# A change to a kernel

A Trainium2 kernel in Tile. Each change is traced through the code before it is run; then its result is given, and at the end why.

## The inputs

The reference program's inputs, by name, type and shape:

~~~text
x: float32 [2, 1024, 256]
ctx_1024: float32 [2, 77, 256]
L0_attn_Wq: float32 [256, 1024]
L0_attn_Wk: float32 [256, 1024]
L0_attn_Wv: float32 [256, 1024]
L0_attn_Wo: float32 [1024, 256]
L0_attn_W_feat: float32 [64, 128]
L0_xattn_Wq: float32 [256, 256]
L0_xattn_Wk: float32 [256, 256]
L0_xattn_Wv: float32 [256, 256]
L0_xattn_lambda_q1: float32 [8]
L0_xattn_lambda_q2: float32 [8]
L0_xattn_lambda_k1: float32 [8]
L0_xattn_lambda_k2: float32 [8]
L0_ffn_gate_w: float32 [16, 256]
L0_ffn_e_bias: float32 [16]
L0_ffn_gate_proj: float32 [16, 128, 256]
L0_ffn_up_proj: float32 [16, 128, 256]
L0_ffn_down_proj: float32 [16, 256, 128]
L0_ffn_shared_gate_w: float32 [128, 256]
L0_ffn_shared_up_w: float32 [128, 256]
L0_ffn_shared_down_w: float32 [256, 128]
~~~

## The kernel

This version passes the check below. Parts that the changes do not touch are left out, as marked.

~~~python
import math
from contextlib import ExitStack
import concourse.bass as bass
import concourse.tile as tile
from concourse import mybir
from concourse.bass import ts
from concourse.masks import make_identity
from concourse._compat import with_exitstack
FP = mybir.dt.float32
FR = mybir.dt.float32r
BF = mybir.dt.bfloat16
HP = mybir.dt.float16
I32 = mybir.dt.int32
U32 = mybir.dt.uint32
AF = mybir.ActivationFunctionType
ALU = mybir.AluOpType
# ... lines 17 to 27 stand in the diff
QP = 2
EPS_DEN = 1e-6
NCTX = 77
XH, XHALF, XDH = 16, 8, 16
LAMBDA_INIT = 0.8
NSTK, SR, SH = 8, 32, 4
VCH = -(-XH // 2 * NCTX // P)
VLAST = XH // 2 * NCTX - (VCH - 1) * P
XU = 2
# ... lines 37 to 44 stand in the diff
NTAB = SH + VCH * VHD + P + 2 * TMAX
FMAX = 3.4028234663852886e38
def bc(ap, shape):
    return ap.to_broadcast(shape)
def halves(h):
    return slice(h * HD, (h + 1) * HD), slice((1 - h) * HD, (2 - h) * HD)
@with_exitstack
def decoder_layer(
    ctx: ExitStack,
    tc: tile.TileContext,
    x, xT, ctxT,
    a_wq, a_wk, a_wv, a_wo, a_wf,
    x_wqT, x_wkT, x_wvT, lq1, lq2, lk1, lk2,
    gate_wT, e_bias, guT, downT, sgT, suT, sdT,
    tables,
    out,
):
    nc = tc.nc
    PSUM = bass.MemoryType.PSUM
    const = ctx.enter_context(tc.tile_pool(name="const", bufs=1))
    psum = ctx.enter_context(tc.tile_pool(name="psum", bufs=2, space=PSUM))
# ... lines 66 to 79 stand in the diff
    nc.gpsimd.memset(causal, 1.0)
    nc.gpsimd.affine_select(
        out=causal, in_=causal, pattern=[[1, P]], compare_op=ALU.is_ge,
        fill=0.0, base=0, channel_multiplier=-1,
    )
    lnf = const.tile([P, 1], FP, name="lnf")
    nc.gpsimd.memset(lnf, -0.5 * math.log(NF))
    mhalf = const.tile([P, NT], FP, name="mhalf")
    nc.gpsimd.memset(mhalf, -0.5)
    before = const.tile([P, NE, NE], FP, name="before")
    nc.gpsimd.memset(before, 1.0)
    nc.gpsimd.affine_select(
        out=before, in_=before, pattern=[[1, NE], [-1, NE]], compare_op=ALU.is_gt,
        fill=0.0, base=0, channel_multiplier=0,
    )
    tab = const.tile([P, NTAB], FP, name="tab")
    nc.sync.dma_start(out=tab, in_=tables)
    own = tab[:, 0:SH]
    vown = tab[:, SH : SH + VCH * VHD].rearrange("p (c h) -> p c h", h=VHD)
    at = SH + VCH * VHD
# ... lines 100 to 111 left out
    bias = const.tile([P, NE], FP, name="bias")
# ... lines 113 to 127 left out
    def layernorm(xb, n, who):
        mv = stats.tile([P, n, 2], FP, tag=f"mv{who}", name="mv")
        for t in range(n):
            st = stats.tile([P, 6], FP, tag=f"st{who}", name="st")
            nc.vector.bn_stats(st, xb[:, t, :])
            nc.vector.bn_aggr(mv[:, t, :], st)
        ve = stats.tile([P, n], FP, tag=f"ve{who}", name="ve")
        nc.vector.tensor_scalar(ve, mv[:, :, 1], LN_EPS, None, ALU.add)
        rstd = stats.tile([P, n], FP, tag=f"rstd{who}", name="rstd")
        nc.gpsimd.tensor_tensor(rstd, ve, mhalf[:, 0:n], ALU.pow)
        shift = stats.tile([P, n], FP, tag=f"shift{who}", name="shift")
        nc.vector.scalar_tensor_tensor(
            shift, mv[:, :, 0], -1.0, rstd, ALU.mult, ALU.mult
        )
        for t in range(n):
            nc.scalar.activation(
                xb[:, t, :], xb[:, t, :], AF.Identity,
                scale=rstd[:, t : t + 1], bias=shift[:, t : t + 1],
            )
    stats = ctx.enter_context(tc.tile_pool(name="st", bufs=2))
    w2 = ctx.enter_context(tc.tile_pool(name="w2", bufs=1))
    pb = ctx.enter_context(tc.tile_pool(name="pb", bufs=2))
    dram = ctx.enter_context(
        tc.tile_pool(name="dram", bufs=1, space=bass.MemoryType.DRAM)
    )
    p1 = ExitStack()
# ... lines 154 to 159 stand in the diff
    wf = []
    for h in range(2):
        mine, other = halves(h)
        w = w1.tile([P, NF], FP, name=f"wf{h}")
# ... lines 164 to 197 stand in the diff
                mm3(pv[:, cc, :], [
                    ((xTb[0][:, kc, ts(c, P)], xTb[1][:, kc, ts(c, P)]),
                     (wvh[0][:, kc, :], wvh[1][:, kc, :])) for kc in range(KC)
                ])
            nc.scalar.copy(
# ... lines 203 to 260 stand in the diff
                    else:
                        nc.vector.tensor_tensor(Sn, pS, S, ALU.add)
                    state[pr] = Sn
                for h in range(2):
                    nc.tensor.matmul(
                        pn[:, cc, h, :], ats[h][:, c, :], vx[:, c, 2 * hp + h, :],
                        start=True, stop=(S is None),
                    )
                    if S is not None:
                        nc.tensor.matmul(
                            pn[:, cc, h, :], qps[h][:, ts(c, P)], S[:, h, :],
                            start=False, stop=True,
                        )
            den = stats.tile([P, 2, 2], FP, tag="den", name="den")
            nc.vector.tensor_scalar(den, pn[:, :, :, HD], EPS_DEN, None, ALU.add)
            rec = stats.tile([P, 2, 2], FP, tag="rec", name="rec")
            nc.vector.reciprocal(rec, den)
            nc.vector.tensor_tensor(
                y[:, ts(c2, 2), :].rearrange("p c (h d) -> p c h d", h=2),
                pn[:, :, :, 0:HD],
                bc(rec.unsqueeze(3), [P, 2, 2, HD]),
# ... lines 282 to 300 stand in the diff
                mm3(po[:, tt, :], [
                    ((yTh[:, hp, ts(t, P)], yTl[:, hp, ts(t, P)]),
                     (woh[0][:, hp, :], woh[1][:, hp, :]))
                    for hp in range(QP)
                ])
            nc.vector.tensor_tensor(
# ... lines 307 to 313 stand in the diff
        def first_part(i, pr):
            if pr == 0:
                made["x"] = load_xT(i)
                load_x(i)
            wqk = [
                load_w(w, ALL, ts(pr, P), [P, KC, P], f"w{nm}", f"w{nm}{pr}", 2)
# ... lines 320 to 360 stand in the diff
    def load2(src, n, name):
        t = w2.tile([P, KC, n], FP, name=name)
        nc.sync.dma_start(out=t, in_=src.rearrange("(kc p) n -> p kc n", p=P))
        return t
    def cross_weights():
        xwq = w2.tile([P, KC, D], FP, name="xwq")
        nc.sync.dma_start(out=xwq, in_=x_wqT.rearrange("(kc p) n -> p kc n", p=P))
        lprod = w2.tile([P, 2, XHALF], FP, name="lprod")
        nc.vector.tensor_tensor(lprod, lam4[:, 0:2, :], lam4[:, 2:4, :], ALU.mult)
        lsum = w2.tile([P, 2], FP, name="lsum")
        nc.vector.tensor_reduce(lsum, lprod, AX.X, ALU.add)
        lexp = w2.tile([P, 2], FP, name="lexp")
        nc.scalar.activation(lexp, lsum, AF.Exp)
        nlam = w2.tile([P, 1], FP, name="nlam")
        nc.vector.tensor_scalar(
            nlam, lexp[:, 1:2], lexp[:, 0:1], LAMBDA_INIT, ALU.subtract, ALU.subtract
        )
        return xwq, nlam
    def context(b):
        cT = pb.tile([P, KC, NCTX], FP, tag="cT", name="cT", bufs=1)
# ... lines 381 to 386 stand in the diff
            for kc in range(KC):
                nc.tensor.matmul(
# ... lines 389 to 394 stand in the diff
        nc.sync.dma_start(
            out=kdr.rearrange("s g p n -> p (s g) n"),
            in_=kq.rearrange("p s g n -> p (s g) n"),
        )
        kst = pb.tile([P, NSTK, NCTX], FP, tag="e", name="kst")
        for j in range(4):
            nc.sync.dma_start(
                out=kst[ts(j, SR), :, :],
                in_=kdr[j % 2].rearrange("g (m r) n -> r (g m) n", r=SR),
            )
        kd = w2.tile([P, NSTK, SH, NCTX], FR, tag="kd", name=f"kd{b}")
        for s in range(NSTK):
            nc.gpsimd.tensor_tensor(
                kd[:, s], bc(kst[:, s, :].unsqueeze(1), [P, SH, NCTX]),
                bc(own.unsqueeze(2), [P, SH, NCTX]), ALU.mult,
# ... lines 410 to 413 left out
        for kc in range(KC):
# ... lines 415 to 417 left out
        vc = pb.tile([NCTX, D], FP, tag="t2", name="vc")
# ... lines 419 to 433 left out
            out=vf[0:VLAST, :, VCH - 1, :], in_=vdr[:, n:, :].rearrange("g p d -> p g d")
        )
        vbd = w2.tile([P, 2, VCH, VHD, XDH], FP, tag="vbd", name=f"vbd{b}")
        for g in range(2):
            for p, c in ((P, slice(0, VCH - 1)), (VLAST, slice(VCH - 1, VCH))):
                nn = c.stop - c.start
                nc.vector.tensor_tensor(
                    vbd[0:p, g, c],
                    bc(vf[0:p, g, c, :].unsqueeze(2), [p, nn, VHD, XDH]),
# ... lines 443 to 449 stand in the diff
        for kc in range(KC):
            for t in range(XU):
                nc.tensor.transpose(pt[:, kc, t, :], xb[:, t, ts(kc, P)], ident)
        nc.scalar.copy(xT_, pt.rearrange("p k t n -> p k (t n)"))
        return xT_
    def mm(out, terms):
# ... lines 456 to 468 stand in the diff
        nc.sync.dma_start(
            out=qdr.rearrange("s g p n -> p (s g) n"),
            in_=qx.rearrange("p s g n -> p (s g) n"),
        )
        qst = pb.tile([P, NSTK, n], FR, tag="qst", name="qst", bufs=2)
        for j in range(4):
            nc.gpsimd.dma_start(
                out=qst[ts(j, SR), :, :],
# ... lines 477 to 499 stand in the diff
        c = stats.tile([P, XH // 2], FP, tag="xc", name="xc")
        nc.vector.scalar_tensor_tensor(
            c, r2[:, :, 1], nlam, den.rearrange("p (h s) -> p h s", s=2)[:, :, 0],
            ALU.mult, ALU.mult,
        )
        e2 = e.rearrange("p (h s) n -> p h s n", s=2)
        d = pb.tile([P, XH // 2, NCTX], FP, tag="d", name="d")
        n = XH // 4
        for h in range(n):
            nc.vector.scalar_tensor_tensor(
                d[:, h, :], e2[:, h, 1, :], c[:, h : h + 1], e2[:, h, 0, :],
                ALU.mult, ALU.add,
            )
        nc.gpsimd.tensor_tensor(
            d[:, n:], e2[:, n:, 1, :], bc(c[:, n:].unsqueeze(2), [P, XH // 2 - n, NCTX]),
            ALU.mult,
        )
        nc.gpsimd.tensor_tensor(d[:, n:], d[:, n:], e2[:, n:, 0, :], ALU.add)
        return d.rearrange("p h n -> p (h n)"), r2[:, :, 0]
    def cross_out(i, t, g, d, r, vbd):
        parts = []
        for c0, c1 in ((0, 4), (4, VCH)):
            pd = ps([P, 4, P], "pd")
            dT = pb.tile([P, 4, P], FP, tag="t2", name="dT")
            rows = P if c1 < VCH else VLAST
# ... lines 525 to 530 left out
        po = ps([P, XH // 2 * XDH], "pxo")
        for c, rows, dTc in parts:
# ... lines 533 to 544 left out
        xb = xs[i][:, t, ts(g, XH // 2 * XDH)]
        nc.vector.tensor_tensor(xb, o.rearrange("p h d -> p (h d)"), xb, ALU.add)
    def moe_weights(pool):
# ... lines 548 to 550 left out
        for kc in range(KC):
            nc.sync.dma_start(out=sh[:, kc, 0:INTER], in_=sgT[ts(kc, P), :])
            nc.sync.dma_start(out=sh[:, kc, INTER:D], in_=suT[ts(kc, P), :])
        nc.sync.dma_start(out=sh[:, KC, :], in_=sdT)
        return gw, sh
    def rank(val, n, tag):
        other = bc(val.unsqueeze(2), [P, XU, n, n])
        mine = bc(val.unsqueeze(3), [P, XU, n, n])
        eq = pb.tile([P, XU, n, n], FP, tag="t2", name="eq")
        gt = pb.tile([P, XU, n, n], FP, tag="t2", name="gt")
        nc.vector.tensor_tensor(eq, other, mine, ALU.is_equal)
        nc.vector.tensor_tensor(
            eq, eq, bc(before[:, 0:n, 0:n].unsqueeze(1), [P, XU, n, n]), ALU.mult
        )
        nc.vector.tensor_tensor(gt, other, mine, ALU.is_gt)
        nc.vector.tensor_tensor(gt, gt, eq, ALU.add)
        rk = stats.tile([P, XU, n], FP, tag=tag, name=tag)
        nc.vector.tensor_reduce(rk, gt, AX.X, ALU.add)
# ... lines 569 to 575 stand in the diff
            nc.sync.dma_start(
                out=batch["x2"][ts(at // XU, XU * P), :].rearrange("(t p) d -> p t d", p=P),
                in_=xb,
            )
            x2 = transposed(xb, "x2")
            pl = ps([P, XU, NE], "pl")
            for t in range(XU):
                mm(pl[:, t, :], [(x2[:, kc, ts(t, P)], gw[:, kc, :]) for kc in range(KC)])
            made["x2"], made["pl"] = x2, pl
        def ranks():
            pl = made["pl"]
            sc = stats.tile([P, XU, NE], FP, tag="sc", name="sc")
            nc.scalar.activation(sc, pl, AF.Exp, scale=-1.0)
            nc.vector.tensor_scalar(sc, sc, 1.0, None, ALU.add)
            nc.vector.reciprocal(sc, sc)
            v = stats.tile([P, XU, NE], FP, tag="v", name="v")
            nc.vector.tensor_tensor(v, sc, bc(bias.unsqueeze(1), [P, XU, NE]), ALU.add)
            NTG = XU * NG
            vp = v.rearrange("p t (g a b) -> p (t g) a b", g=NG, b=2)
            mm = stats.tile([P, NTG, 2, 2], FP, tag="mm", name="mm")
# ... lines 596 to 631 left out
        def shared_expert():
            x2 = made["x2"]
            n = XU * P
            pg = ps([P, 2, n], "pgs")
            for g in range(2):
                mm(pg[:, g, :], [(shared[:, kc, ts(g, P)], x2[:, kc, :])
                                 for kc in range(KC)])
            hid = gated(pg[:, 0, :], pg[:, 1, :], pb, "s", [P, n])
            po = ps([P, XU, D], "pso")
            for t in range(XU):
                mm(po[:, t, :], [(hid[:, ts(t, P)], shared[:, KC, :])])
            nc.vector.scalar_tensor_tensor(xb, po, 0.5, xb, ALU.mult, ALU.add)
        return [logits, shared_expert, ranks]
    def gated(g, u, pool, tag, shape, bufs=1):
        th = pool.tile(shape, FP, tag=f"{tag}th", name=f"{tag}th", bufs=bufs)
        nc.scalar.activation(th, g, AF.Tanh, scale=0.5)
        nc.vector.scalar_tensor_tensor(th, th, 1.0, g, ALU.add, ALU.mult)
# ... lines 649 to 658 stand in the diff
            "rank": pb.tile([P, n, NE], FP, tag=f"brank{b}", name="brank", bufs=1),
            "sel": pb.tile([P, n, NE], BF, tag=f"bsel{b}", name="bsel", bufs=1),
        }
    def dispatch(batch):
        sel, erk = batch["sel"], batch["rank"]
        n, slots = batch["n"], batch["slots"]
        pc = ps([P, n + 1, NE], "pc")
        nc.tensor.matmul(
            pc[:, 0:n, :], tri, sel, start=True, stop=False, skip_group_check=True
# ... lines 668 to 678 left out
        cmp = pb.tile([P, NE, n], FP, tag="t2", name="dcmp")
# ... lines 680 to 683 left out
        nt = stats.tile([P, NE], FP, tag="nt", name="nt")
        nc.vector.tensor_reduce(nt, cmp, AX.X, ALU.add)
        bf = pb.tile([P, NE, NE], FP, tag="t2", name="dbf")
        nc.vector.tensor_tensor(
            bf, before, bc(nt.unsqueeze(1), [P, NE, NE]), ALU.mult
        )
        t0 = stats.tile([P, NE], FP, tag="t0", name="t0")
        nc.vector.tensor_reduce(t0, bf, AX.X, ALU.add)
        t1 = stats.tile([P, NE], FP, tag="t1", name="t1")
        nc.vector.tensor_tensor(t1, t0, nt, ALU.add)
        ec = pb.tile([1, slots, NE], FP, tag="e", name="dec")
        nc.vector.tensor_tensor(
            ec, bc(t1[0:1].unsqueeze(1), [1, slots, NE]),
            bc(col[0:1, 0:slots].unsqueeze(2), [1, slots, NE]), ALU.is_le,
        )
        ef = stats.tile([1, slots], FP, tag="ef", name="ef")
# ... lines 700 to 706 stand in the diff
        nc.vector.tensor_scalar(t0, t0, float(P), None, ALU.mult)
        nc.vector.tensor_tensor(
            pos, pc[:, 0:n, :], bc(t0.unsqueeze(1), [P, n, NE]), ALU.add
        )
        oh = pb.tile([P, n, NE], FP, tag="doh", name="doh", bufs=1)
        pw = pb.tile([P, n, NE], FP, tag="dpw", name="dpw", bufs=1)
        slot = pb.tile([P, TOP_K, n], FP, tag="dslot", name="dslot", bufs=1)
        wk = pb.tile([P, TOP_K, n], FP, tag="dwk", name="dwk")
        for k in range(TOP_K):
            nc.vector.tensor_scalar(oh, erk, float(k), None, ALU.is_equal)
            for src, dst in ((pos, slot), (batch["w"], wk)):
                nc.vector.tensor_tensor(pw, oh, src, ALU.mult)
                nc.vector.tensor_reduce(dst[:, k, :], pw, AX.X, ALU.add)
        batch["wk"] = wk
        si = pb.tile([P, TOP_K, n], I32, tag="dsi", name="dsi")
# ... lines 722 to 731 left out
        pt = ps([P, slots], "ptok")
        for k in range(TOP_K):
            for t0_ in range(0, n, NT):
# ... lines 735 to 741 left out
                nc.vector.tensor_tensor(
                    om, bc(col[:, 0:slots].unsqueeze(1), [P, NT, slots]),
                    bc(sf[:, k, tt].unsqueeze(2), [P, NT, slots]), ALU.is_equal,
                )
                nc.gpsimd.tensor_tensor(
                    om, om, bc(tok[:, tt].unsqueeze(2), [P, NT, slots]), ALU.mult
                )
                for t in range(NT):
                    nc.tensor.matmul(
                        pt, oj[:, t, :], om[:, t, :],
                        start=(k + t0_ + t == 0),
                        stop=(k == TOP_K - 1 and t0_ + t == n - 1),
                    )
        ti = pb.tile([P, slots], I32, tag="dti", name="dti")
        nc.vector.tensor_copy(ti, pt)
# ... lines 757 to 765 stand in the diff
                nc.gpsimd.indirect_dma_start(
                    out=yk, out_offset=None, in_=batch["y"],
                    in_offset=bass.IndirectOffsetOnAxis(
                        ap=batch["slot"].bitcast(U32)[:, k, t : t + 1], axis=0
                    ),
                )
                nc.vector.scalar_tensor_tensor(
                    xb[:, 0, :], yk, batch["wk"][:, k, t : t + 1], xb[:, 0, :],
# ... lines 774 to 792 stand in the diff
            lag = 1
            for n in range(20):
                for j, u in enumerate(unit):
                    if n >= j * lag and next(u, None) is not None:
                        yield
        def stages(u):
            weigh(u, 0)
            yield True
            for n in range(1, 1 + 2 * XU):
                weigh(u, n)
                if len(waiting[u]) > 1:
                    waiting[u].pop(0)()
                yield True
            waiting[u].pop(0)()
            yield True
# ... lines 808 to 817 stand in the diff
                nc.gpsimd.indirect_dma_start(
                    out=xg[:, j, :], out_offset=None, in_=batch["x2"],
                    in_offset=bass.IndirectOffsetOnAxis(
                        ap=batch["token"].bitcast(U32)[:, 2 * s + j : 2 * s + j + 1],
                        axis=0,
                    ),
                )
            xgs[s] = xg
        def turn(s):
            xg = xgs.pop(s)
            px = ps([P, 2, KC, P], "pxg")
            for j in range(2):
                for kc in range(KC):
# ... lines 831 to 870 stand in the diff
                out=batch["y"][ts(s, 2 * P), :].rearrange("(j p) d -> p j d", p=P), in_=y
# ... lines 872 to 885 stand in the diff
            dispatch(groups[b])
            moe.append(experts(groups[b]))
            moe.append(combine(groups[b]))
            yield
    def step(work, due):
        while due >= 1 and work:
            if next(work[0], work) is work:
                work.pop(0)
            else:
                due -= 1
        return due if work else 0.0
    made, moe, side = {}, [], []
    main = attention()
    due = 0.0
    for i in range(NBLK):
        if i == 1:
            xwq, nlam = cross_weights()
            gw, shared = moe_weights(w2)
            groups = [new_group(b) for b in range(len(GROUPS))]
# ... lines 905 to 924 stand in the diff
_LAM = [f"L0_xattn_lambda_{s}" for s in ("q1", "q2", "k1", "k2")]
def kernel(**inputs):
    import numpy as np
    import concourse.bacc as bacc
    from concourse.bass_utils import run_bass_kernel_spmd
    a = {k: np.asarray(v) for k, v in inputs.items()}
    x = a["x"].reshape(B * T, D)
    args = {"x": x, "xT": x.T, "ctxT": a["ctx_1024"].transpose(0, 2, 1)}
    for n in _ATTN:
        args[n] = a[n]
    for n in ("Wq", "Wk", "Wv"):
        args[f"L0_xattn_{n}T"] = a[f"L0_xattn_{n}"].T
    for n in _LAM:
        args[n] = a[n].reshape(1, XHALF)
    args["gate_wT"] = a["L0_ffn_gate_w"].T
# ... lines 940 to 958 left out
    for name, v in args.items():
        v = np.ascontiguousarray(v)
        arrays[f"in_{name}"] = v
        aps.append(
            nc.dram_tensor(
# ... lines 964 to 966 left out
    aps.append(nc.dram_tensor("out_0", (B * T, D), FP, kind="ExternalOutput").ap())
# ... lines 968 to 971 left out
~~~

## The check

Each version is built for the chip and then run in the instruction-level simulator with its race detector on. The run must end, and the outputs must be finite and agree with the reference within bounds. A version can fail by a data race, a semaphore race, a deadlock, NaN or inf, wrong values, a read of memory that it has not written, or a refusal by the build. The simulator fills memory that was never written with NaN and refuses most reads of bytes that still belong to an earlier tile. Tile gives a tile its slot at its first write; tiles of one tag take their slots in the order in which the code first writes them, while other ready work may be reordered; a deadlock over slots is found when the kernel is built.

## Change 1, to the kernel above

~~~diff
--- before.py
+++ after.py
@@ -17,11 +17,10 @@
 AX = mybir.AxisListType
 P = 128
 B, T, D = 2, 1024, 256
-ROW = T // P
-SIZES = (4, 4, 4, 2, 2)
-STARTS = [sum(SIZES[:i]) for i in range(len(SIZES))]
-NBLK = len(SIZES)
-NT = max(SIZES)
+BLK = 512
+NBLK = B * T // BLK
+BPB = T // BLK
+NT = BLK // P
 KC = D // P
 H, HD, NF = 16, 64, 128
 NPAIR = H // 2
@@ -37,8 +36,8 @@
 VHD = 3
 NE, INTER = 16, 128
 TOP_K = 4
-GROUPS = ((0, 3), (3, 5))
-TMAX = max(sum(SIZES[a:b]) for a, b in GROUPS)
+GROUPS = ((0, 3), (3, 4))
+TMAX = max((b - a) * NT for a, b in GROUPS)
 NG, EPG = 4, 4
 TOPK_GROUP, SCALING = 2, 2.5
 LN_EPS = 1e-5
@@ -66,14 +65,14 @@
     BANKS = {"pj": 2, "nm": 2, "x": 4}
     PS = {
         "pj": "pv ppq ppk pfqp pfkpT pat pk pxg py",
-        "nm": "pn pS pyT po pgu",
+        "nm": "pn pS pyT po pgu pht",
         "x": "s pkx pvx pt pq pd pxo pl pgs pso pc ptok",
     }
     PS = {n: tag for tag, names in PS.items() for n in names.split()}
     def ps(shape, name):
         tag = PS[name]
         return psum.tile(shape, FP, tag=tag, name=name, bufs=BANKS[tag])
-    xs = [const.tile([P, n, D], FP, name=f"xs{i}") for i, n in enumerate(SIZES)]
+    xs = [const.tile([P, NT, D], FP, name=f"xs{i}") for i in range(NBLK)]
     ident = const.tile([P, P], FP, name="ident")
     make_identity(nc, ident)
     causal = const.tile([P, P], FP, name="causal")
@@ -154,6 +153,8 @@
     w1 = p1.enter_context(tc.tile_pool(name="w1", bufs=1))
     pa = p1.enter_context(tc.tile_pool(name="pa", bufs=2))
     ph = p1.enter_context(tc.tile_pool(name="ph", bufs=3))
+    p2 = ExitStack()
+    pw = p2.enter_context(tc.tile_pool(name="pw", bufs=2))
     wf_raw = w1.tile([P, NF], FP, name="wf_raw")
     nc.sync.dma_start(out=wf_raw[0:HD, :], in_=a_wf)
     nc.sync.dma_start(out=wf_raw[HD:P, :], in_=a_wf)
@@ -164,34 +165,32 @@
         nc.vector.tensor_copy(w[mine, :], wf_raw[mine, :])
         nc.gpsimd.memset(w[other, :], -0.5)
         wf.append(w)
-    def tokens(i):
-        return slice(STARTS[i] * P, (STARTS[i] + SIZES[i]) * P)
     def load_xT(i):
-        n = SIZES[i] * P
-        h = pa.tile([P, KC, n], FR, tag="xTh", name=f"xTh{i}", bufs=1)
-        l = pa.tile([P, KC, n], FR, tag="xTl", name=f"xTl{i}", bufs=1)
+        h = pw.tile([P, KC, BLK], FR, tag="xTh", name=f"xTh{i}", bufs=1)
+        l = pw.tile([P, KC, BLK], FR, tag="xTl", name=f"xTl{i}", bufs=1)
         for kc in range(KC):
-            raw = pa.tile([P, n], FP, tag="raw", name=f"xraw{i}", bufs=2)
-            nc.sync.dma_start(out=raw, in_=xT[ts(kc, P), tokens(i)])
+            raw = pw.tile([P, BLK], FP, tag="raw", name=f"xraw{i}", bufs=2)
+            nc.sync.dma_start(out=raw, in_=xT[ts(kc, P), ts(i, BLK)])
             split(h[:, kc, :], l[:, kc, :], raw)
         return h, l
     def load_x(i):
         nc.sync.dma_start(
-            out=xs[i], in_=x[tokens(i), :].rearrange("(t p) d -> p t d", p=P)
+            out=xs[i], in_=x[ts(i, BLK), :].rearrange("(t p) d -> p t d", p=P)
         )
     def load_w(src, rows, cols, shape, tag, name, bufs):
-        raw = pa.tile(shape, FP, tag="raw", name=f"{name}r", bufs=2)
+        raw = pw.tile(shape, FP, tag="raw", name=f"{name}r", bufs=2)
         nc.sync.dma_start(
             out=raw, in_=src[rows, cols].rearrange("(c p) n -> p c n", p=P)
         )
-        h = pa.tile(shape, FR, tag=f"{tag}h", name=f"{name}h", bufs=bufs)
-        l = pa.tile(shape, FR, tag=f"{tag}l", name=f"{name}l", bufs=bufs)
+        pool = pa if tag == "wo" else pw
+        h = pool.tile(shape, FR, tag=f"{tag}h", name=f"{name}h", bufs=bufs)
+        l = pool.tile(shape, FR, tag=f"{tag}l", name=f"{name}l", bufs=bufs)
         split(h, l, raw)
         return h, l
-    def values(xTb, wvh, nt):
-        vx = pa.tile([P, nt, 2 * QP, HD + 1], FP, tag="vx", name="vx")
+    def values(xTb, wvh):
+        vx = pa.tile([P, NT, 2 * QP, HD + 1], FP, tag="vx", name="vx")
         nc.gpsimd.memset(vx[:, :, :, HD : HD + 1], 1.0)
-        for c2 in range(nt // 2):
+        for c2 in range(NT // 2):
             pv = ps([P, 2, 2 * QP * HD], "pv")
             for cc in range(2):
                 c = 2 * c2 + cc
@@ -203,58 +202,58 @@
                 vx[:, ts(c2, 2), :, 0:HD], pv.rearrange("p c (h d) -> p c h d", d=HD)
             )
         return vx
-    def stacks(xTb, w, nm, n):
-        pp = ps([P, n], f"pp{nm}")
+    def stacks(xTb, w, nm):
+        pp = ps([P, BLK], f"pp{nm}")
         mm3(pp, [((w[0][:, kc, :], w[1][:, kc, :]),
                   (xTb[0][:, kc, :], xTb[1][:, kc, :])) for kc in range(KC)])
         out = []
         for h in range(2):
             mine, other = halves(h)
-            s = pa.tile([P, n], FP, tag="st", name=f"{nm}s{h}", bufs=6)
+            s = pa.tile([P, BLK], FP, tag="st", name=f"{nm}s{h}", bufs=6)
             nc.scalar.copy(s[mine, :], pp[mine, :])
             nc.scalar.activation(s[other, :], pp[mine, :], AF.Square)
             out.append(s)
         return out
-    def feature(s, h, nm, n):
-        pf = ps([P, n], f"pf{nm}")
+    def feature(s, h, nm):
+        pf = ps([P, BLK], f"pf{nm}")
         nc.tensor.matmul(pf, wf[h], s, start=True, stop=True)
-        f = ph.tile([P, n], FP, tag=nm, name=nm, bufs=4 if nm == "qp" else 2)
+        f = ph.tile([P, BLK], FP, tag=nm, name=nm, bufs=4 if nm == "qp" else 2)
         nc.scalar.activation(f, pf, AF.Exp, bias=lnf)
         return f
-    def inside(qp, kpT, last, nt):
-        pat = ps([P, nt, P], "pat")
-        for c in range(nt):
+    def inside(qp, kpT, last):
+        pat = ps([P, NT, P], "pat")
+        for c in range(NT):
             nc.tensor.matmul(
                 pat[:, c, :], kpT[:, ts(c, P)], qp[:, ts(c, P)], start=True, stop=True
             )
-        at = ph.tile([P, nt, P], FP, tag="at", name="at", bufs=2)
+        at = ph.tile([P, NT, P], FP, tag="at", name="at", bufs=2)
         nc.vector.scalar_tensor_tensor(
-            at, pat, FMAX, bc(causal.unsqueeze(1), [P, nt, P]), ALU.min, ALU.mult
-        )
-        n = nt - 1 if last else nt
-        pk = ps([P, nt, NF], "pk")
+            at, pat, FMAX, bc(causal.unsqueeze(1), [P, NT, P]), ALU.min, ALU.mult
+        )
+        n = NT - 1 if last else NT
+        pk = ps([P, NT, NF], "pk")
         for c in range(n):
             nc.tensor.transpose(pk[:, c, :], kpT[:, ts(c, P)], ident)
-        kp = ph.tile([P, nt, NF], FP, tag="kp", name="kp", bufs=2)
+        kp = ph.tile([P, NT, NF], FP, tag="kp", name="kp", bufs=2)
         nc.scalar.copy(kp[:, 0:n, :], pk[:, 0:n, :])
         return at, kp
     state = [None] * NPAIR
-    def outputs(pr, first, last, qps, ats, kps, vx, nt):
+    def outputs(pr, first, last, qps, ats, kps, vx, yTh, yTl):
         hp = pr % QP
-        y = pa.tile([P, nt, 2 * HD], FP, tag="y", name="y", bufs=1)
-        for c2 in range(nt // 2):
+        y = pa.tile([P, NT, 2 * HD], FP, tag="y", name="y", bufs=1)
+        for c2 in range(NT // 2):
             pn = ps([P, 2, 2, HD + 1], "pn")
             for cc in range(2):
                 c = 2 * c2 + cc
                 S = None if first and c == 0 else state[pr]
-                if not (last and c == nt - 1):
+                if not (last and c == NT - 1):
                     pS = ps([P, 2, HD + 1], "pS")
                     for h in range(2):
                         nc.tensor.matmul(
                             pS[:, h, :], kps[h][:, c, :], vx[:, c, 2 * hp + h, :],
                             start=True, stop=True,
                         )
-                    kept = {"tag": f"S{pr}", "bufs": 1} if c == nt - 1 else {"tag": "S"}
+                    kept = {"tag": f"S{pr}", "bufs": 1} if c == NT - 1 else {"tag": "S"}
                     Sn = pa.tile([P, 2, HD + 1], FP, name=f"S{pr}", **kept)
                     if S is None:
                         nc.vector.tensor_copy(Sn, pS)
@@ -282,19 +281,18 @@
                 ALU.mult,
             )
         return y
-    def turned(pr, y, yTh, yTl, nt):
+    def turned(pr, y, yTh, yTl):
         hp = pr % QP
-        pyT = ps([P, nt, P], "pyT")
-        for c in range(nt):
+        pyT = ps([P, NT, P], "pyT")
+        for c in range(NT):
             nc.tensor.transpose(pyT[:, c, :], y[:, c, :], ident)
         pyT = pyT.rearrange("p c t -> p (c t)")
         nc.scalar.copy(yTh[:, hp, :], pyT)
         nc.vector.tensor_tensor(
             yTl[:, hp, :], pyT, yTh[:, hp, :].bitcast(FP), ALU.subtract
         )
-    def projected(i, qt, yTh, yTl):
-        woh = load_w(a_wo, ts(qt, QP * P), ALL, [P, QP, D], "wo", f"wo{qt}", 1)
-        for t2 in range(SIZES[i] // 2):
+    def projected(i, qt, woh, yTh, yTl):
+        for t2 in range(NT // 2):
             po = ps([P, 2, D], "po")
             for tt in range(2):
                 t = 2 * t2 + tt
@@ -307,7 +305,7 @@
                 xs[i][:, ts(t2, 2), :], po, xs[i][:, ts(t2, 2), :], ALU.add
             )
         if qt == NPAIR // QP - 1:
-            layernorm(xs[i], SIZES[i], "a")
+            layernorm(xs[i], NT, "a")
     ALL = slice(0, D)
     def attention():
         made = {}
@@ -320,41 +318,46 @@
                 for w, nm in ((a_wq, "q"), (a_wk, "k"))
             ]
             made["stacks"] = [
-                stacks(made["x"], w, nm, SIZES[i] * P) for w, nm in zip(wqk, ("q", "k"))
+                stacks(made["x"], w, nm) for w, nm in zip(wqk, ("q", "k"))
             ]
             if pr % QP == 0:
                 qt = pr // QP
                 wvh = load_w(
                     a_wv, ALL, ts(qt, QP * P), [P, KC, QP * P], "wv", f"wv{qt}", 1
                 )
-                made["vx"] = values(made["x"], wvh, SIZES[i])
+                made["vx"] = values(made["x"], wvh)
+            else:
+                qt = pr // QP
+                made["wo"] = load_w(
+                    a_wo, ts(qt, QP * P), ALL, [P, QP, D], "wo", f"wo{qt}", 1
+                )
         order = [(i, pr) for i in range(NBLK) for pr in range(NPAIR)]
         first_part(*order[0])
         behind = None
         for n, (i, pr) in enumerate(order):
-            nt = SIZES[i]
-            first = STARTS[i] % ROW == 0
-            last = (STARTS[i] + nt) % ROW == 0
+            first = i % BPB == 0
+            last = i % BPB == BPB - 1
             (qst, kst), vx = made["stacks"], made["vx"]
             feats = [
-                (feature(qst[h], h, "qp", nt * P), feature(kst[h], h, "kpT", nt * P))
-                for h in range(2)
+                (feature(qst[h], h, "qp"), feature(kst[h], h, "kpT")) for h in range(2)
             ]
             if behind is not None:
                 turned(*behind[1])
                 if behind[0] is not None:
                     projected(*behind[0])
-            ats, kps = zip(*[inside(*feats[h], last, nt) for h in range(2)])
+            ats, kps = zip(*[inside(*feats[h], last) for h in range(2)])
             if n + 1 < len(order):
                 first_part(*order[n + 1])
+                if n + 2 == len(order):
+                    yield "loaded"
             if pr % QP == 0:
-                yTh = pa.tile([P, QP, nt * P], FR, tag="yTh", name="yTh", bufs=1)
-                yTl = pa.tile([P, QP, nt * P], FR, tag="yTl", name="yTl", bufs=1)
+                yTh = pa.tile([P, QP, BLK], FR, tag="yTh", name="yTh", bufs=1)
+                yTl = pa.tile([P, QP, BLK], FR, tag="yTl", name="yTl", bufs=1)
             y = outputs(
-                pr, first, last, [f[0] for f in feats], ats, kps, vx, nt
-            )
-            done = (i, pr // QP, yTh, yTl) if pr % QP == QP - 1 else None
-            behind = (done, (pr, y, yTh, yTl, nt))
+                pr, first, last, [f[0] for f in feats], ats, kps, vx, yTh, yTl
+            )
+            done = (i, pr // QP, made["wo"], yTh, yTl) if pr % QP == QP - 1 else None
+            behind = (done, (pr, y, yTh, yTl))
             yield i
         turned(*behind[1])
         projected(*behind[0])
@@ -381,6 +384,7 @@
         nc.sync.dma_start(out=cT, in_=ctxT[b].rearrange("(kc p) n -> p kc n", p=P))
         xwk = pb.tile([P, KC, D], FP, tag="e", name="xwk")
         nc.sync.dma_start(out=xwk, in_=x_wkT.rearrange("(kc p) n -> p kc n", p=P))
+        kx = w2.tile([P, 2, SH, NCTX], FP, tag="kx", name=f"kx{b}")
         kq = pb.tile([P, 2, 2, NCTX], FP, tag="t2", name="kq")
         for g in range(2):
             pk = ps([P, NCTX], "pkx")
@@ -389,6 +393,10 @@
                     pk, xwk[:, kc, ts(g, P)], cT[:, kc, :],
                     start=(kc == 0), stop=(kc == KC - 1),
                 )
+            nc.vector.tensor_tensor(
+                kx[:, g], bc(pk.unsqueeze(1), [P, SH, NCTX]),
+                bc(own.unsqueeze(2), [P, SH, NCTX]), ALU.mult,
+            )
             nc.vector.tensor_copy(kq[:, 0, g, :].bitcast(FR), pk)
             nc.vector.tensor_tensor(kq[:, 1, g, :], pk, kq[:, 0, g, :], ALU.subtract)
         kdr = dram.tile([2, 2, P, NCTX], FP, name=f"kdr{b}")
@@ -443,7 +451,7 @@
                     bc(vown[0:p, c, :].unsqueeze(3), [p, nn, VHD, XDH]),
                     ALU.mult,
                 )
-        return kd, vbd
+        return (kd, kx), vbd
     def transposed(xb, nm):
         xT_ = pb.tile([P, KC, XU * P], FP, tag="xa", name=nm)
         pt = ps([P, KC, XU, P], "pt")
@@ -456,13 +464,16 @@
         for n, (l, r) in enumerate(terms):
             nc.tensor.matmul(out, l, r, start=(n == 0), stop=(n == len(terms) - 1))
     SCALE = 1.0 / math.sqrt(XHALF)
-    def cross_queries(i, u, xwq):
+    def cross_queries(i, u, xwq, direct):
         x1 = transposed(xs[i][:, ts(u, XU), :], "x1")
         n = XU * P
         qx = pb.tile([P, 2, 2, n], FP, tag="e", name="qx")
         pq = ps([P, 2, n], "pq")
         for g in range(2):
             mm(pq[:, g, :], [(xwq[:, kc, ts(g, P)], x1[:, kc, :]) for kc in range(KC)])
+        if direct:
+            nc.scalar.copy(qx[:, 0], pq)
+            return qx[:, 0]
         nc.scalar.copy(qx[:, 0].bitcast(FR), pq)
         nc.vector.tensor_tensor(qx[:, 1], pq, qx[:, 0], ALU.subtract)
         qdr = dram.tile([2, 2, P, n], FP, name=f"qdr{i}{u}")
@@ -477,23 +488,42 @@
                 in_=qdr[j // 2].rearrange("g (m r) n -> r (g m) n", r=SR),
             )
         return qst
-    def cross_weigh(qst, g, kd, nlam):
+    def cross_weigh(qst, g, kd, nlam, spread, direct):
+        def scores(g, m):
+            s = ps([P, SH, NCTX], "s")
+            if direct:
+                rows = ts(m, SR)
+                q, k = qst[rows, g, :], kd[1][rows, g]
+            else:
+                q, k = qst[:, g * NSTK // 2 + m, :], kd[0][:, g * NSTK // 2 + m]
+            nc.tensor.matmul(s, q, k, start=True, stop=True)
+            return s
         e = pb.tile([P, XH, NCTX], FP, tag="e", name="e")
-        mx = stats.tile([P, XH], FP, tag="mx", name="mx")
-        for m in range(NSTK // 2):
-            s = ps([P, SH, NCTX], "s")
-            nc.tensor.matmul(
-                s, qst[:, g * NSTK // 2 + m, :], kd[:, g * NSTK // 2 + m],
-                start=True, stop=True,
-            )
-            hs = ts(m, SH)
-            nc.vector.tensor_reduce(mx[:, hs], s, AX.X, ALU.max)
-            nc.vector.tensor_tensor(
-                e[:, hs, :], s, bc(mx[:, hs].unsqueeze(2), [P, SH, NCTX]), ALU.subtract
-            )
-        nc.scalar.activation(e, e, AF.Exp, scale=SCALE)
         den = stats.tile([P, XH], FP, tag="xden", name="xden")
-        nc.vector.tensor_reduce(den, e, AX.X, ALU.add)
+        if spread:
+            nm = stats.tile([P, XH], FP, tag="mx", name="nm")
+            for m in range(NSTK // 2):
+                s = scores(g, m)
+                hs = ts(m, SH)
+                nc.vector.tensor_reduce(nm[:, hs], s, AX.X, ALU.max)
+                nc.vector.tensor_scalar(nm[:, hs], nm[:, hs], -SCALE, None, ALU.mult)
+                for j in range(SH):
+                    h = m * SH + j
+                    nc.scalar.activation(
+                        e[:, h, :], s[:, j, :], AF.Exp, scale=SCALE,
+                        bias=nm[:, h : h + 1], accum_out=den[:, h : h + 1],
+                    )
+        else:
+            mx = stats.tile([P, XH], FP, tag="mx", name="mx")
+            for m in range(NSTK // 2):
+                s = scores(g, m)
+                hs = ts(m, SH)
+                nc.vector.tensor_reduce(mx[:, hs], s, AX.X, ALU.max)
+                nc.vector.tensor_tensor(
+                    e[:, hs, :], s, bc(mx[:, hs].unsqueeze(2), [P, SH, NCTX]), ALU.subtract
+                )
+            nc.scalar.activation(e, e, AF.Exp, scale=SCALE)
+            nc.vector.tensor_reduce(den, e, AX.X, ALU.add)
         r = stats.tile([P, XH], FP, tag="xr", name="xr", bufs=3)
         nc.vector.reciprocal(r, den)
         r2 = r.rearrange("p (h s) -> p h s", s=2)
@@ -569,7 +599,7 @@
         return rk
     def route(i, u, gw, shared, batch):
         xb = xs[i][:, ts(u, XU), :]
-        at = STARTS[i] - batch["tile"] + u * XU
+        at = (i - batch["block"]) * NT + u * XU
         made = {}
         def logits():
             layernorm(xb, XU, "x")
@@ -649,10 +679,10 @@
         nc.vector.tensor_tensor(th, th, u, ALU.mult)
         return th
     def new_group(b):
-        n = sum(SIZES[slice(*GROUPS[b])])
+        n = (GROUPS[b][1] - GROUPS[b][0]) * NT
         slots = n * TOP_K + NE
         return {
-            "tile": STARTS[GROUPS[b][0]], "n": n, "slots": slots,
+            "block": GROUPS[b][0], "n": n, "slots": slots,
             "x2": dram.tile([n * P, D], FP, name=f"x2d{b}"),
             "y": dram.tile([slots * P, D], FP, name=f"yd{b}"),
             "w": pb.tile([P, n, NE], FP, tag=f"bw{b}", name="bw", bufs=1),
@@ -700,7 +730,7 @@
         nc.vector.tensor_reduce(ef, ec, AX.X, ALU.add)
         ei = pb.tile([1, slots], I32, tag="ei", name="ei")
         nc.vector.tensor_scalar(
-            ei, ef, float(NE - 1), None, ALU.min
+            ei, ef, float(NE - 1), float(D), ALU.min, ALU.mult
         )
         batch["expert"] = ei
         pos = pb.tile([P, n, NE], FP, tag="dpos", name="dpos", bufs=1)
@@ -757,9 +787,7 @@
         batch["token"] = ti
     def combine(batch):
         for t in range(batch["n"]):
-            at = batch["tile"] + t
-            i = max(j for j in range(NBLK) if STARTS[j] <= at)
-            ti = at - STARTS[i]
+            i, ti = batch["block"] + t // NT, t % NT
             xb = xs[i][:, ti : ti + 1, :]
             for k in range(TOP_K):
                 yk = pe.tile([P, D], FP, tag="yk", name="yk", bufs=8)
@@ -774,19 +802,20 @@
                     ALU.mult, ALU.add,
                 )
             layernorm(xb, 1, "c")
-            nc.sync.dma_start(out=out[ts(at, P), :], in_=xb[:, 0, :])
+            nc.sync.dma_start(out=out[ts(i * NT + ti, P), :], in_=xb[:, 0, :])
             yield
     def cross(i, ctxb, batch):
         kd, vbd = ctxb
+        tail = i == NBLK - 1
         def weigh(u, n):
             if n == 0:
-                qsts[u] = cross_queries(i, u, xwq)
+                qsts[u] = cross_queries(i, u, xwq, True and tail)
                 return
             t, g = u * XU + (n - 1) // 2, (n - 1) % 2
-            d, r = cross_weigh(qsts[u][:, :, ts(t % XU, P)], g, kd, nlam)
+            d, r = cross_weigh(qsts[u][:, :, ts(t % XU, P)], g, kd, nlam, False and tail, True and tail)
             waiting[u].append(lambda: cross_out(i, t, g, d, r, vbd))
         def units():
-            unit = [stages(u) for u in range(SIZES[i] // XU)]
+            unit = [stages(u) for u in range(NT // XU)]
             for u in unit:
                 next(u)
                 yield
@@ -808,10 +837,26 @@
             for part in route(i, u, gw, shared, batch):
                 part()
                 yield True
-        qsts, waiting = {}, [[] for _ in range(SIZES[i] // XU)]
+        qsts, waiting = {}, ([], [])
         yield from units()
+    def expert_weights():
+        gu = w3.tile([P, KC, NE, D], FP, name="wgu")
+        dn = w3.tile([P, NE, D], FP, name="wdn")
+        EH = 4
+        for e0 in range(0, NE, EH):
+            es = slice(e0, e0 + EH)
+            for kc in range(KC):
+                nc.sync.dma_start(
+                    out=gu[:, kc, es, :],
+                    in_=guT[es, ts(kc, P), :].rearrange("e p n -> p e n"),
+                )
+            nc.sync.dma_start(
+                out=dn[:, es, :], in_=downT[es, :, :].rearrange("e p n -> p e n")
+            )
+        return gu.rearrange("p c e d -> p c (e d)"), dn.rearrange("p e d -> p (e d)")
     def experts(batch):
-        xgs, xts, hids, gus, dns, regs = {}, {}, {}, {}, {}, {}
+        gu, dn = made["experts"]
+        xgs, xts, hids, regs = {}, {}, {}, {}
         def gather(s):
             xg = pe.tile([P, 2, D], FP, tag="xg", name="xg", bufs=4)
             for j in range(2):
@@ -831,40 +876,33 @@
                     nc.tensor.transpose(px[:, j, kc, :], xg[:, j, ts(kc, P)], ident)
             xts[s] = pe.tile([P, 2, KC, P], FP, tag="xgT", name="xgT", bufs=3)
             nc.scalar.copy(xts[s], px)
-        def load(s):
+        def up(s):
             if s % EL == 0:
                 _, regs[s // EL] = nc.values_load_multi_w_load_instructions(
                     batch["expert"][0:1, 2 * s : 2 * (s + EL)],
-                    engines=[mybir.EngineType.SP], min_val=0, max_val=NE - 1,
+                    engines=[mybir.EngineType.PE], min_val=0, max_val=(NE - 1) * D,
                     skip_runtime_bounds_check_because="clamped where it is computed",
                 )
-            gus[s], dns[s] = [], []
+            xT_ = xts.pop(s)
+            pg = ps([P, 2, 2, INTER], "pgu")
             for j in range(2):
                 r = regs[s // EL][2 * (s % EL) + j]
-                gu = pe.tile([P, KC, D], FP, tag="gu", name="gu", bufs=12)
-                nc.sync.dma_start(
-                    out=gu,
-                    in_=guT[bass.ds(r, 1), :, :].rearrange("e (k p) n -> p (e k) n", p=P),
-                )
-                dn = pe.tile([P, D], FP, tag="dn", name="dn", bufs=12)
-                nc.sync.dma_start(
-                    out=dn, in_=downT[bass.ds(r, 1), :, :].rearrange("e p n -> p (e n)")
-                )
-                gus[s].append(gu)
-                dns[s].append(dn)
-        def up(s):
-            xT_, gu = xts.pop(s), gus.pop(s)
-            pg = ps([P, 2, 2, P], "pgu")
+                mm(pg[:, j].rearrange("p h i -> p (h i)"), [
+                    (xT_[:, j, kc, :], gu[:, kc, bass.ds(r, D)]) for kc in range(KC)
+                ])
+            hids[s] = gated(pg[:, :, 0], pg[:, :, 1], pe, "e", [P, 2, INTER], 2)
+        def over(s):
+            pt = ps([P, 2, P], "pht")
             for j in range(2):
-                for h in range(2):
-                    mm(pg[:, h, j, :], [(gu[j][:, kc, ts(h, INTER)], xT_[:, j, kc, :])
-                                        for kc in range(KC)])
-            hids[s] = gated(pg[:, 0], pg[:, 1], pe, "e", [P, 2, P], 2)
+                nc.tensor.transpose(pt[:, j, :], hids[s][:, j, :], ident)
+            hids[s] = pe.tile([P, 2, P], FP, tag="hT", name="hT", bufs=2)
+            nc.scalar.copy(hids[s], pt)
         def down(s):
-            hid, dn = hids.pop(s), dns.pop(s)
+            hid = hids.pop(s)
             py = ps([P, 2, D], "py")
             for j in range(2):
-                mm(py[:, j, :], [(hid[:, j, :], dn[j])])
+                r = regs[s // EL][2 * (s % EL) + j]
+                mm(py[:, j, :], [(hid[:, j, :], dn[:, bass.ds(r, D)])])
             y = pe.tile([P, 2, D], FP, tag="ey", name="ey", bufs=3)
             nc.scalar.copy(y, py)
             nc.sync.dma_start(
@@ -872,14 +910,14 @@
             )
         EL = 4
         n = batch["slots"] // 2
-        for s in range(n + 4):
-            for stage, ahead in ((load, 0), (gather, 0), (turn, 2), (up, 3), (down, 4)):
+        for s in range(n + 5):
+            for stage, ahead in ((gather, 0), (turn, 2), (up, 3), (over, 4), (down, 5)):
                 if 0 <= s - ahead < n:
                     stage(s - ahead)
             yield
     def behind(i):
-        if STARTS[i] % ROW == 0:
-            made["ctx"] = context(STARTS[i] // ROW)
+        if i % BPB == 0:
+            made["ctx"] = context(i // BPB)
         b = [i < g[1] for g in GROUPS].index(True)
         yield from cross(i, made["ctx"], groups[b])
         if i == GROUPS[b][1] - 1:
@@ -905,20 +943,26 @@
         if i > 0:
             side.append(behind(i - 1))
         for _ in range(NPAIR):
-            next(main)
+            if next(main) == "loaded":
+                p2.close()
+                w3 = ctx.enter_context(
+                    tc.tile_pool(name="w3", bufs=1, side="right", reuse_waits="tile")
+                )
+                made["experts"] = expert_weights()
+                next(main)
             due = step(side, due + 2.5)
     next(main, None)
     p1.close()
+    pe = ctx.enter_context(tc.tile_pool(name="pe", bufs=2, reuse_waits="tile"))
     step(side, 100)
-    pe = ctx.enter_context(tc.tile_pool(name="pe", bufs=2))
     side.append(behind(NBLK - 1))
     due = 0.0
     while side:
         step(side, 1)
-        due = step(moe, due + 3)
+        due = step(moe, due + 2)
     last, rest = moe[-2:], moe[:-2]
     due = 0.0
-    while last:
+    while last or rest:
         step(last, 1)
         due = step(rest, due + 1)
 _ATTN = ["L0_attn_Wq", "L0_attn_Wk", "L0_attn_Wv", "L0_attn_Wo", "L0_attn_W_feat"]
~~~

### Trace

1. Hunks in order.
- Constants: four blocks of 512 tokens, NT=4, BPB=2, GROUPS ((0,3),(3,4)), TMAX=12 as before (4+4+4), so NTAB is unchanged.
- PSUM name "pht" joins tag "nm"; `xs` becomes four [P,4,256] tiles.
- New pool `pw` under `p2`; `raw`, xTh/xTl, wq/wk/wv move into it; "wo" stays in `pa`.
- `values`, `stacks`, `feature`, `inside`, `outputs`, `turned` use fixed NT/BLK.
- The `wo` load moves from `projected` to `first_part` on odd pr; tags woh/wol, bufs=1.
- `attention` yields "loaded" once.
- `context` adds `kx` (pool w2, tag "kx", bufs 1) and returns (kd, kx).
- `cross_queries` and `cross_weigh` gain `direct`, used for the tail block; `spread` is `False and tail`.
- `route`, `new_group`, `combine` index by block; `ei` is multiplied by D.
- `expert_weights` keeps all experts in pool `w3`; `load` goes; registers load on PE; new stage `over`.
- Main loop: `p2.close()`, `w3` opened, `pe` opened earlier, last loop `while last or rest`.

2. The moved `wo` load, by hand. Iteration n runs `projected(behind)`, then `first_part(order[n+1])`, then forms `done`.
- n=0 (pr 0): `first_part(0,1)` loads wo0. n=1: `first_part(0,2)` is even and leaves `made["wo"]`; `done` takes wo0.
- n=2: `projected(0,0,wo0)` is traced, then `first_part(0,3)` loads wo1.
- n=7: `first_part(1,0)` is even; `done` holds wo3, loaded at n=6.
- n=30 loads wo3 of block 3; n=31 has no `first_part`; the final `projected` reads it.
Can bufs=1 deadlock? Each new wo tile is written after the `projected` that reads the previous one, and that `projected` needs nothing from the new load. The line `projected(*behind[0])` standing above `first_part` closes it.

3. The "loaded" yield. `n + 2 == len(order)` holds at n=30, after the last `first_part`. The `next(main)` for i=3, pr=6 receives it, and the extra `next(main)` finishes n=30. All users of `pw` tiles (`split`, `mm3` in `stacks` and `values`) are traced inside `first_part`; of the tiles made there, later code reads only `st`, `vx`, `wo`, from `pa`. `p2.close()` therefore follows the last access. `p2` is opened after `p1`'s pools and closed before them. `w3` sits on `side="right"`, so `p1.close()` still pops the top of its own side. The Trainium skill does not say what `side` does.

4. Space per partition at the moment `w3` opens.
- w3: gu 2·16·256·4 = 32768, dn 16384, together 48 KiB.
- pw, freed: xTh+xTl 8 KiB, raw 4, wq and wk 8, wv 4: 24 KiB.
- pa: wo 4, vx 2·4160, st 12, y 2, yT 8, S 10·520: about 40 KiB. ph: 16 KiB.
- const: xs 16, plus ident, causal, before, tab: about 19 KiB printed.
- w2: xwq 2, kd 9856 B, kx 2464 B, vbd 1920 B, shared 3: about 19 KiB.
- pb printed: "e" 2·4928, "t2", "d" 2·2464, qst 2·8 KiB, xa 4, group tiles: roughly 50 to 60 KiB.
The printed parts reach about 200 KiB with `pw` gone, against about 208 usable by the Trainium skill's "SBUF — State Buffer". Several tiles are left out, so the total cannot be formed; a refusal does not follow from the printed lines. After `p1.close()` about 56 KiB more are free for `pe`: xg 8, xgT 6, eth 2, hT 2, ey 6, yk 8 = 32 KiB.

5. `kx`. `pk` [P,77] in PSUM is the one PSUM input; `own` is SBUF. `kx[:, g]` is written for g=0,1 before any read. Context 0's `kx` is written and never read, so its slot frees for context 1, traced in `behind(2)`. `behind(3)` skips `context` and reads `made["ctx"]` of batch 1, which is right for block 3.

6. Direct scores against the stacked form. Stack (g,m), row j·32+r holds feature g·128+m·32+r; q takes parts `j // 2`, k parts `j % 2`, summing (qh+ql)(kh+kl) masked by `own[p]`. Eight features per half-head and SH=4 give 32 rows, so the mask depends on p mod 32, the same for each j. Direct: `qst[rows, g, :]` is `qx[32m:32m+32, 0, g, tokens]`, and `kd[1][rows, g]` is the masked key on the same rows. The sum matches. Both operands are fp32 and start at partition 0, 32, 64, 96, which the Trainium skill's "TensorE: Matmul & The Clock Gate" lists as tile positions. Output 4·77·4 = 1232 B fits a bank. Could different row tiles write one bank? Each m takes its own `ps(..., "s")` tile, and a reused slot waits on the VectorE readers of the earlier tile.

7. Lifetime of `qx` in direct mode. It now holds a slot of tag "e", bufs 2, until the unit's last scores matmul. `units` first calls `next(u)` for each of NT//XU = 2 units:
- unit 0, `weigh(0,0)`: `qx = pb.tile([P, 2, 2, n], FP, tag="e", name="qx")` is written; slot A.
- unit 1, `weigh(1,0)`: second `qx`; slot B.
- unit 0, `weigh(0,1)`: `e = pb.tile([P, XH, NCTX], FP, tag="e", name="e")` needs a third slot.
Before the change `qx` was released after its DMA to `qdr`, and `qst` lived under its own tag. Now `return qx[:, 0]` keeps it for `weigh(u,1..4)`.

8. Can either slot free itself? `qx0` is read by 16 scores matmuls, four per `weigh`. Each writes an `s` tile of tag "x", 4 banks. Each `s` is read by the `tensor_tensor` that writes `e[:, hs, :]`, so it is released only once `e` has a slot. `weigh(0,1)` takes four `s` tiles, all four banks, and none is released. The next "x" tile in code order is an `s` of `weigh(1,1)` or `weigh(0,2)`, and it has no bank. So `qx0` and `qx1` keep unread-yet readers, neither releases, and `e` never gets a slot. The cycle: e waits on qx, qx on later scores, scores on PSUM, PSUM on e. `pb` is opened with `bufs=2`, and neither tile line overrides it. It holds on every schedule.

9. Experts, briefly. `ei` = min(ef,15)·256, at most 3840; `bass.ds(r, D)` ends at 4096 = NE·D, in bounds, on the moving operand. `pg[:, j]` is tokens × (gate, up), 1 KiB per j, 2 KiB in all. `over` transposes the hidden tile so that `down` has INTER on partitions. eth, bufs 2: written in `up(s)`, read in `over(s)` one trip later, two live. hT likewise. Slots 64 and 32 give n = 32 and 16, multiples of EL=4.

10. Indices. `route`: block 3, `at` = 0 or 2 in a group of n=4; block 2 gives 8, 10 of 12. `combine`: t=11 gives i=2, ti=3, row tile 11; group 1 gives 12 to 15. `first`/`last` match two blocks per row.

11. Weighing. The slot cycle of steps 7 and 8 in the tail block is certain and is found when the kernel is built. A space refusal (step 4) is possible but not shown by the printed lines. The forecast is a deadlock over tag "e" and the "x" banks.

Verdict before the run: it deadlocks (chance of passing: 6 in 100).

### Result

The version deadlocked.

~~~text
DeadlockException: Deadlock detected!
Tile e_8031 (needed by I-8037, InstTensorTensor from kernel.py::522) is waiting for a slot of tag 'e' (without tag= or offset=, a tile's tag is its name) of pool 'pb' (bufs=2); all of that tag's slots are held by qx_7942, qx_7970.
Tile s_8128 (needed by I-8129, InstMatmult from kernel.py::499) is waiting for a slot of tag 'x' of pool 'psum' (bufs=4); all of that tag's slots are held by s_8034, s_8038, s_8042, s_8046.
If the tiles on a line above must be live at the same time, raise bufs= for their tag or give some of them another tag.
  line 1012, in kernel: with tile.TileContext(nc, schedule_with_timeline_sim=True) as tc:
~~~

## Trying a fix

Steps 7 and 8 found this: `qx_7942` and `qx_7970` hold tag 'e' of `pb`, `e_8031` waits, and `s_8034` to `s_8046` hold the 'x' banks that `s_8128` needs. The direct `qx` needs slots outside 'e'; tag "qst", unused by the tail, already has two.

~~~diff
--- before.py
+++ after.py
@@ -468,11 +468,12 @@
         x1 = transposed(xs[i][:, ts(u, XU), :], "x1")
         n = XU * P
-        qx = pb.tile([P, 2, 2, n], FP, tag="e", name="qx")
         pq = ps([P, 2, n], "pq")
         for g in range(2):
             mm(pq[:, g, :], [(xwq[:, kc, ts(g, P)], x1[:, kc, :]) for kc in range(KC)])
         if direct:
-            nc.scalar.copy(qx[:, 0], pq)
-            return qx[:, 0]
+            qd = pb.tile([P, 2, n], FP, tag="qst", name="qd", bufs=2)
+            nc.scalar.copy(qd, pq)
+            return qd
+        qx = pb.tile([P, 2, 2, n], FP, tag="e", name="qx")
         nc.scalar.copy(qx[:, 0].bitcast(FR), pq)
         nc.vector.tensor_tensor(qx[:, 1], pq, qx[:, 0], ALU.subtract)
~~~

Two `qd` tiles take the slots of block 2's `qst` tiles, whose scores are all traced earlier, and leave both 'e' slots to the `e` tiles. Each `qd` needs 2 KiB in an 8 KiB slot, so `pb` does not grow. Faults that the deadlock may have hidden are the PE registers of `experts` and the row-tiled scores. None is shown by the printed lines, so passing is more likely than not. Chance of passing: 72 in 100.

The patched version passed the check.

The run confirms that the deadlock is gone and that the space, PE-register and row-tile doubts of the forecast did not come true; no part was tested alone, and the patched version was not run on a chip. The patch cures the fault, gives up nothing of the change and adds no slot. Raising `bufs` of tag "e" to 4 in `pb` is another place, at two more slots of 4928 B; it was not tried, and whether those bytes fit beside `w3` is not shown.

## Why change 1 failed

The deciding rule is in the message: tiles of one tag that must be live together need that many `bufs`. At least three were needed under tag "e", one per unit for the direct queries and one for `e`, and two existed. In the starting kernel `qx` carried the same tag, but the DMA to `qdr` was its last reader, and the scores read `qst` under a tag of its own.

On a chip. The build stops while the instructions are being ordered, so no program exists and nothing reaches a chip.

The trace in hindsight. Steps 7 and 8 decided it.

Step 4 is false in "ph: 16 KiB": qp 8, kpT 4, at 4 and kp 4 make 20 KiB. Its "about 56 KiB more" is therefore about 59 KiB for `pa` and `ph`.

The patched version keeps every other line of the change and passes. That settles the space doubt of steps 4 and 11: the pools fit. It also bears out the closing order of step 3, where the effect of `side="right"` was a guess, and the direct scores of step 6, where the `own` mask was inferred from constants.

To carry over. When a new path returns a tile that used to be a short-lived staging buffer, count how many tiles of its tag must now be live at once across interleaved units, including the tile its own consumers write, and compare that with the tag's `bufs`.
